# A change to a kernel

A Trainium2 kernel in raw Bass. Each change is traced through the code before it is run; then its result is given, and at the end why.

## The inputs

The reference program's inputs, by name, type and shape:

~~~text
x: float32 [2, 512, 128]
ctx_512: float32 [2, 77, 64]
L0_attn_Wqkv_w: float32 [128, 128]
L0_attn_Wqkv_b: float32 [128]
L0_attn_U: float32 [8, 32]
L0_attn_Wo_w: float32 [128, 128]
L0_xattn_Wq: float32 [128, 128]
L0_xattn_Wkv: float32 [256, 64]
L0_xattn_Wo: float32 [128, 128]
L0_ffn_w1: float32 [8, 352, 128]
L0_ffn_w2: float32 [8, 128, 352]
L0_ffn_w3: float32 [8, 352, 128]
L0_ffn_new_w1: float32 [1, 352, 128]
L0_ffn_new_w2: float32 [1, 128, 352]
L0_ffn_new_w3: float32 [1, 352, 128]
L0_ffn_gate_weight: float32 [8, 128]
L0_ffn_new_gate_weight: float32 [1, 128]
L0_ffn_gate_bias: float32 [1]
L1_attn_W_dt: float32 [128, 128]
L1_attn_b_dt: float32 [128]
L1_attn_W_B: float32 [16, 128]
L1_attn_W_C: float32 [16, 128]
L1_attn_D_param: float32 [128]
L1_attn_A_log: float32 [128, 16]
L1_attn_gamma: float32 [128]
L1_attn_beta: float32 [128]
L1_xattn_Wq: float32 [128, 128]
L1_xattn_bq: float32 [128]
L1_xattn_Wk: float32 [64, 128]
L1_xattn_bk: float32 [128]
L1_xattn_Wv: float32 [64, 128]
L1_xattn_bv: float32 [128]
L1_xattn_Wo: float32 [128, 128]
L1_xattn_bo: float32 [128]
L1_ffn_g1: float32 [128]
L1_ffn_g2: float32 [128]
L1_ffn_wq: float32 [128, 1024]
L1_ffn_wk: float32 [128, 256]
L1_ffn_wv: float32 [128, 256]
L1_ffn_wo: float32 [1024, 128]
L1_ffn_router_w: float32 [128, 8]
L1_ffn_router_b: float32 [8]
L1_ffn_w1: float32 [8, 128, 256]
L1_ffn_w2: float32 [8, 128, 256]
L1_ffn_w3: float32 [8, 256, 128]
L2_attn_WQ: float32 [128, 128]
L2_attn_bQ: float32 [128]
L2_attn_WK: float32 [128, 128]
L2_attn_bK: float32 [128]
L2_attn_WV: float32 [128, 128]
L2_attn_bV: float32 [128]
L2_attn_WO: float32 [128, 128]
L2_attn_bO: float32 [128]
L2_attn_WQr: float32 [8, 16]
L2_attn_WKr: float32 [8, 16]
L2_xattn_Wq: float32 [128, 1024]
L2_xattn_Wk: float32 [64, 1024]
L2_xattn_Wv: float32 [64, 1024]
L2_xattn_Wo: float32 [1024, 128]
L2_xattn_bo: float32 [128]
L2_ffn_router_weight: float32 [32, 128]
L2_ffn_router_bias: float32 [32]
L2_ffn_gate_w: float32 [32, 64, 128]
L2_ffn_up_w: float32 [32, 64, 128]
L2_ffn_down_w: float32 [32, 128, 64]
L2_ffn_shared_gate_w: float32 [128, 128]
L2_ffn_shared_up_w: float32 [128, 128]
L2_ffn_shared_down_w: float32 [128, 128]
L3_attn_proj: float32 [16, 8, 32]
L3_attn_w_qkv: float32 [384, 128]
L3_attn_w_out: float32 [128, 128]
L3_attn_b_out: float32 [128]
L3_attn_gamma: float32 [128]
L3_attn_beta: float32 [128]
L3_attn_w1: float32 [512, 128]
L3_attn_b1: float32 [512]
L3_attn_w2: float32 [128, 512]
L3_attn_b2: float32 [128]
L3_xattn_ln1_g: float32 [128]
L3_xattn_ln1_b: float32 [128]
L3_xattn_ln2_g: float32 [128]
L3_xattn_ln2_b: float32 [128]
L3_xattn_a1_wq: float32 [16, 128, 32]
L3_xattn_a1_wk: float32 [16, 128, 32]
L3_xattn_a1_wv: float32 [16, 128, 32]
L3_xattn_a1_li1_w: float32 [512, 128]
L3_xattn_a1_li1_b: float32 [128]
L3_xattn_a1_lnx_g: float32 [128]
L3_xattn_a1_lnx_b: float32 [128]
L3_xattn_a1_lny_g: float32 [128]
L3_xattn_a1_lny_b: float32 [128]
L3_xattn_a1_ln3_g: float32 [128]
L3_xattn_a1_ln3_b: float32 [128]
L3_xattn_a1_li2_w: float32 [128, 512]
L3_xattn_a1_li2_b: float32 [512]
L3_xattn_a1_li3_w: float32 [512, 128]
L3_xattn_a1_li3_b: float32 [128]
L3_xattn_a2_wq: float32 [16, 128, 32]
L3_xattn_a2_wk: float32 [16, 64, 32]
L3_xattn_a2_wv: float32 [16, 64, 32]
L3_xattn_a2_li1_w: float32 [512, 128]
L3_xattn_a2_li1_b: float32 [128]
L3_xattn_a2_lnx_g: float32 [128]
L3_xattn_a2_lnx_b: float32 [128]
L3_xattn_a2_lny_g: float32 [64]
L3_xattn_a2_lny_b: float32 [64]
L3_xattn_a2_ln3_g: float32 [128]
L3_xattn_a2_ln3_b: float32 [128]
L3_xattn_a2_li2_w: float32 [128, 512]
L3_xattn_a2_li2_b: float32 [512]
L3_xattn_a2_li3_w: float32 [512, 128]
L3_xattn_a2_li3_b: float32 [128]
L3_ffn_W_r: float32 [128, 128]
L3_ffn_W_k: float32 [128, 128]
L3_ffn_W_v: float32 [128, 128]
L3_ffn_mu_r: float32 [128]
L3_ffn_mu_k: float32 [128]
~~~

## The kernel

This version passes the check below. Parts that the changes do not touch are left out, as marked.

~~~python
import itertools
from collections import namedtuple
from contextlib import ExitStack
import numpy as np
import concourse.bass as bass
from concourse import mybir
from concourse.alu_op_type import AluOpType as ALU
ACT = mybir.ActivationFunctionType
F32 = mybir.dt.float32
BF16 = mybir.dt.bfloat16
U32 = mybir.dt.uint32
AX_X = mybir.AxisListType.X
P = 128
B, S = 2, 512
TOK = B * S
NT = TOK // P
ST = S // P
HEADS = 16
SK = 77
CTX = 64
# ... lines 21 to 24 left out
        self.sem, self.base, self.sent = sem, 0, 0
    def up(self, n=1):
        self.sent += n
        return self.sem
    def at(self, n):
        return self.base + n
def width(pack):
    return sum(cols for _, _, cols in MATRICES[pack])
# ... lines 33 to 39 left out
    def big1(self, a, n):
        return self.big[0][:, a:a + n]
    def big2(self, a, n):
        return self.big[1][:, a:a + n]
    def big3(self, a, n):
        return self.big[2][:, a:a + n]
    def m(self, name):
        return self.matrices[name]
    def row(self, name):
        i = row_names().index(name)
        return self.rows[:, i * P:(i + 1) * P]
    def col(self, name, n=1):
        at = 0
        for other, k in col_names():
            if other == name:
                return self.cols[:, at:at + n]
            at += k
        raise KeyError(name)
    def fetch(self, sp, pack):
        memory, at = self.memories[pack]
# ... lines 60 to 66 left out
    def await_loads(self, *packs):
        with self.nc.Block() as block:
            @block.sync
            def _(sp):
                for pack in packs:
                    sp.wait_ge(self.loaded[pack], 16)
def counter(c, name):
    if name not in c.counters:
        c.counters[name] = Signal(c.ctx.enter_context(c.nc.semaphore(name)))
    s = c.counters[name]
    s.base = s.sent
    return s
def seq(eng, step, ins):
    ins.then_inc(step.up(), 1)
    eng.wait_ge(step.sem, step.sent)
# ... lines 82 to 125 left out
def matmul_stream(c, units, load=None, beside=None):
    nc = c.nc
    product_ready, act_freed, dve_freed = counter(c, "product_ready"), counter(c, "act_freed"), counter(c, "dve_freed")
    dve_step = counter(c, "dve_step")
# ... lines 130 to 136 left out
    with nc.Block() as block:
# ... lines 138 to 140 left out
        def _(pe):
            for u, (products, _, _, _, _) in enumerate(units):
                if u >= 8:
                    who, n = freed[u - 8]
                    s = act_freed if who == "act" else dve_freed
                    pe.wait_ge(s.sem, s.at(n))
                for k, (lhsT, rhs) in enumerate(products):
                    last = nc.tensor.matmul(bank(u), lhsT, rhs, start=(k == 0), stop=(k == len(products) - 1))
                last.then_inc(product_ready.up(), 1)
        @block.scalar
        def _(act):
            for u, unit in enumerate(units):
                if unit[3] == "act":
                    act.wait_ge(product_ready.sem, product_ready.at(u + 1))
                    unit[4](act, bank(u)).then_inc(act_freed.up(), 1)
        @block.vector
        def _(dve):
            if beside:
                beside(dve, dve_step)
            for u, unit in enumerate(units):
                if unit[3] == "dve":
                    dve.wait_ge(product_ready.sem, product_ready.at(u + 1))
                    unit[4](dve, bank(u), dve_step).then_inc(dve_freed.up(), 1)
def act_copy(c, dst, bias=None, scale=1.0, func=None):
    def emit(act, bank):
        if bias is None and func is None and isinstance(scale, float):
            return c.nc.scalar.copy(dst, bank)
        return c.nc.scalar.activation(dst, bank, func or ACT.Identity, bias=0.0 if bias is None else bias, scale=scale)
    return emit
def dve_copy(c, dst, bias=None, row=None):
# ... lines 171 to 177 left out
def halves(c, products, rows, dst, bias=None, first="act"):
    other = "dve" if first == "act" else "act"
    out = []
    for half, who in ((0, first), (1, other)):
# ... lines 182 to 185 left out
Norm = namedtuple("Norm", "out eps rms second rows plain turned plain_turned", defaults=(1e-5, False, None, None, None, (), None))
Front = namedtuple("Front", "src dst bf make", defaults=(False, None))
def product_of(c, srcT, w, n=1):
    return lambda t: [(srcT[:, i, t * P:(t + 1) * P], w[:, i * P:(i + 1) * P]) for i in range(n)]
# ... lines 190 to 194 left out
    if b is None:
        return eng.tensor_scalar(dst, src, g, None, ALU.mult)
    return eng.tensor_scalar(dst, src, g, b, ALU.mult, ALU.add)
# ... lines 198 to 209 stand in the diff
        self.front_ready, self.front_act, self.front_dve, self.sum_ready, self.stats_ready, self.rstd_ready, self.shift_ready = (
            counter(c, name(x)) for x in ("front_ready", "front_act", "front_dve", "sum_ready", "stats_ready", "rstd_ready", "shift_ready"))
# ... lines 212 to 217 stand in the diff
        return range(half * ST, (half + 1) * ST)
    def front_bank(self, half):
        return (self.c.banks_bf if self.front.bf else self.c.bank)[self.FRONT[half]]
# ... lines 221 to 228 left out
    def add_up(self, pe, half):
        c = self.c
        for k, t in enumerate(self.tiles(half)):
            products = self.product(t)
            for i, (lhsT, rhs) in enumerate(products):
                last = c.nc.tensor.matmul(c.bank[self.SUM[half]][:, k * P:(k + 1) * P], lhsT, rhs, start=(i == 0), stop=(i == len(products) - 1))
            if k == ST - 1:
                last.then_inc(self.sum_ready.up(), 1)
            yield
    def pe_first(self, pe, heads_done=None):
        if heads_done:
            heads_done(pe, 0)
        if self.front:
            self.turn_front(pe, 0)
            yield
            pe.wait_ge(self.front_dve.sem, self.front_dve.at(1))
        yield from self.add_up(pe, 0)
    def leave(self):
        self.FRONT, self.TURNED = (4, 6), (0, None, 6, None)
        if not self.front:
            self.SUM = (2, 5)
        return self
    def front_second(self, pe):
        if self.front:
            self.turn_front(pe, 1)
    def product_second(self, pe):
        if self.front:
            pe.wait_ge(self.front_act.sem, self.front_act.at(1))
        yield from self.add_up(pe, 1)
    def leave_second(self, summed=False):
        self.begun, self.summed = True, summed
        self.TURNED = (self.TURNED[0], None, 6, None)
        return self
    def await_moved(self, eng, half):
        eng.wait_ge(self.moved.sem, self.moved.at(half + 1))
    def first_half(self, dve):
# ... lines 265 to 280 stand in the diff
            self.c.nc.scalar.copy(self.front.dst[:, S:2 * S], self.front_bank(1)[:, 0:S]).then_inc(self.front_act.up(), 1)
    def pe_rest(self, pe, heads_done=None):
        c, final = self.c, self.final
# ... lines 284 to 286 left out
        for _ in self.product_second(pe):
# ... lines 288 to 290 left out
        for half in range(2 if final.plain_turned is not None else 0):
# ... lines 292 to 296 left out
    def turn_pair(self, pe, pair):
        c = self.c
        pe.wait_ge(self.norm_ready.sem, self.norm_ready.at(pair + 1))
# ... lines 300 to 313 left out
    def turn_half(self, pe, half):
        c = self.c
        pe.wait_ge(self.norm_ready.sem, self.norm_ready.at(2 * half + 2))
        for k, t in enumerate(self.tiles(half)):
            last = c.nc.tensor.transpose(c.bank[self.TURNED[2 * half]][:, k * P:(k + 1) * P], self.final.out[:, t, :], c.ident[:])
        last.then_inc(self.turned_ready.up(2), 2)
    def move_half(self, act, half):
        scalar = self.c.nc.scalar
        act.wait_ge(self.turned_ready.sem, self.turned_ready.at(2 * half + 2))
        for dst, g, b in self.final.turned:
            d, src = dst[:, half * S:(half + 1) * S], self.c.bank[self.TURNED[2 * half]][:, :]
            if g is None:
                last = scalar.copy(d, src)
# ... lines 327 to 332 stand in the diff
        for k, t in enumerate(self.tiles(0)):
            last = c.nc.scalar.activation(s.plain[:, t, :], self.source(0, t), ACT.Identity, bias=c.shift[:, 0, k:k + 1],
                                          scale=c.both[:, 0, 0, k:k + 1])
# ... lines 336 to 351 left out
    def scale(self, i, t):
# ... lines 353 to 355 left out
    def own_sum(self, dve, half):
        vector, ts = self.c.nc.vector, slice(half * ST, (half + 1) * ST)
        dve.wait_ge(self.sum_ready.sem, self.sum_ready.at(half + 1))
        if self.weigh:
            seq(dve, self.step, self.weigh(dve, self.step, half, self.c.bank[self.SUM[half]]))
            return
        base = self.base if self.row is None else self.total
        psum = self.c.bank[self.SUM[half]].rearrange("p (t f) -> p t f", t=ST)
        seq(dve, self.step, vector.tensor_tensor(self.total[:, ts, :], psum, base[:, ts, :], ALU.add))
    def own_stats(self, dve, i, half):
        c, s, ts, step = self.c, self.steps[i], slice(half * ST, (half + 1) * ST), self.step
# ... lines 367 to 377 left out
        if s.second is None:
            vector.tensor_scalar(var, var, s.eps, None, ALU.add).then_inc(self.stats_ready.up(), 1)
# ... lines 380 to 383 left out
        if s.rows:
            for t in self.tiles(half):
                last = vector.scalar_tensor_tensor(out=s.out[:, t, :], in0=self.source(i, t), scalar=mv[:, t, 0:1], in1=s.rows[0],
                                                   op0=ALU.subtract, op1=ALU.mult)
            seq(dve, step, last)
# ... lines 389 to 395 stand in the diff
        for t in self.tiles(half):
            if s.rows:
                b = s.rows[1] if len(s.rows[1].shape) == 2 else s.rows[1][:, t, :]
# ... lines 399 to 404 left out
            if s is self.final and t % 2:
                last.then_inc(self.norm_ready.up(), 1)
        if s is not self.final:
            seq(dve, step, last)
    def dve_first(self, dve, heads_done=None):
# ... lines 410 to 412 left out
        if self.front:
            if self.front.make:
                if heads_done:
                    heads_done(dve, 0)
                self.front.make(dve, self.step, 0).then_inc(self.front_made.up(), 1)
            dve.wait_ge(self.front_ready.sem, self.front_ready.at(1))
            vector.tensor_copy(self.front.dst[:, 0:S], self.front_bank(0)[:, 0:S]).then_inc(self.front_dve.up(), 1)
    def dve_rest(self, dve, heads_done=None):
        c, final, n = self.c, self.final, len(self.steps)
        vector = c.nc.vector
        if self.front and self.front.make:
            if heads_done:
                heads_done(dve, 1)
            self.front.make(dve, self.step, 1).then_inc(self.front_made.up(), 1)
        for half in range(2):
# ... lines 428 to 441 left out
        if final.plain_turned is not None:
            dve.wait_ge(self.plain_turned.sem, self.plain_turned.at(2))
            vector.tensor_copy(final.plain_turned[:, S:2 * S], c.bank[self.FRONT[1]][:, :])
    def powers(self, pool):
# ... lines 446 to 454 stand in the diff
            power = c.nc.gpsimd.tensor_tensor(c.both[:, half], c.spread[:, half], c.minus_half[:, 0:2 * ST].rearrange("p (z t) -> p z t", z=2),
                                              ALU.pow)
        power.then_inc(self.rstd_ready.up(), 1)
    def act_rest(self, act):
        c, final = self.c, self.final
# ... lines 460 to 462 left out
        for i, s in enumerate(self.steps):
            for half in range(0 if s.plain is None else 1 if s is final else 2):
                shifts += 1
                act.wait_ge(self.shift_ready.sem, self.shift_ready.at(shifts))
                for k, t in enumerate(self.tiles(half)):
                    last = scalar.activation(s.plain[:, t, :], self.source(i, t), ACT.Identity, bias=c.shift[:, half, k:k + 1],
                                             scale=c.both[:, half, 0, k:k + 1])
# ... lines 470 to 475 left out
        if self.store is not None:
            for half in range(2):
                ts = slice(half * ST, (half + 1) * ST)
                act.wait_ge(self.norm_ready.sem, self.norm_ready.at(2 * half + 2))
                act.dma_start(self.store[:, ts, :], final.out[:, ts, :]).then_inc(c.stored, 16)
            act.wait_ge(c.stored, 32)
def norms(c, *args, load=None, **kwargs):
    own = Norms(c, *args, **kwargs)
# ... lines 484 to 487 left out
        def _(pe):
            for _ in own.pe_first(pe):
                pass
            own.pe_rest(pe)
        @block.vector
        def _(dve):
            own.dve_first(dve)
            own.dve_rest(dve)
        @block.gpsimd
        def _(pool):
            own.powers(pool)
        @block.scalar
        def _(act):
            own.act_rest(act)
def row_attention(c, key_tiles, dk, queries, keys, vop, scale, Y, mask=None, projections=(), needs=None, finish=None, defer=False,
# ... lines 503 to 508 left out
        early = late = 0
    HB = 2 if dk == 64 else 4
    W = P // HB
    turned = dk == 8
# ... lines 513 to 518 left out
    units = [(j, tl) for tl in ([list(range(ST))] if packed else [[t] for t in range(ST)]) for j in range(HB)]
# ... lines 520 to 537 left out
     projected, project_free, dve_step, added, den_ready, den_moved, ones_ready) = (counter(c, n) for n in (
         "ring_ready", "ring_free", "negmax_ready", "score_ready", "exp_ready", "value_ready", "out_moved", "inverse_ready",
         "masked_ready", "cleared", "room_cleared", "projected", "project_free", "dve_step", "added", "den_ready", "den_moved", "ones_ready"))
# ... lines 541 to 563 left out
    def place(g):
        b, k = groups[g]
        return Y[:, k, b * S:(b + 1) * S]
    project_banks = [4 + n % 2 if n < early else 2 + n % 4 for n in range(len(projections))]
    def project_bank(n):
        _, rows, cols = projections[n][:3]
        return c.bank[project_banks[n]][0:rows, 0:cols]
    def project(pe, n):
        products, _, _, _, after = projections[n]
# ... lines 573 to 587 left out
        rows = slice(W * j, W * j + W)
# ... lines 589 to 725 left out
        bank = RING[n % NR]
# ... lines 727 to 746 left out
        seq(dve, dve_step, nc.vector.scalar_tensor_tensor(out=hi, in0=m, scalar=-2.0, in1=m, op0=ALU.mult, op1=ALU.add))
# ... lines 748 to 768 left out
        rc = c.RC[:, s % 2]
# ... lines 770 to 776 left out
    def normalise(dve, g):
        n = next(emptied)
        dve.wait_ge(ring_ready.sem, ring_ready.at(n + 1))
        nc.vector.tensor_tensor(place(g), place(g), RING[n % NR][:, :], ALU.mult).then_inc(ring_free.up(), 1)
    def move_out(act, g):
        s = g // per_batch
        act.wait_ge(value_ready.sem, value_ready.at((g + 1) * nkt))
        if added_up:
            nc.scalar.copy(place(g), OV[:, :]).then_inc(out_moved.up(), 1)
# ... lines 786 to 791 left out
        last = nc.scalar.copy(place(g), OV[:, :])
# ... lines 793 to 800 left out
    with nc.Block() as block:
        @block.tensor
        def _(pe):
            for pack in loads:
                pe.wait_ge(c.loaded[pack], 16)
            if prior:
# ... lines 807 to 814 left out
                if not prior.begun:
                    prior.turn_half(pe, 0)
                    prior.await_moved(pe, 0)
# ... lines 818 to 828 left out
            if projections:
                pe.wait_ge(project_free.sem, project_free.at(len(projections)))
# ... lines 831 to 866 left out
        def _(act):
            if prior:
                prior.move_front(act)
            for n, (_, _, _, empty, _) in enumerate(projections):
# ... lines 871 to 876 stand in the diff
            for r in range(R + 3):
                if ended(r - 2) is not None:
                    move_out(act, ended(r - 2))
# ... lines 880 to 884 left out
                for pair in range(r * pairs, (r + 1) * pairs):
# ... lines 886 to 890 left out
                    nc.scalar.activation(E[pair % NEP][0:size, :, n0:S], SC[pair % 2][0:size, :, n0:S], ACT.Exp,
                                         scale=scale).then_inc(exp_ready.up(), 1)
# ... lines 893 to 895 left out
        def _(dve):
# ... lines 897 to 908 left out
            if turned and prior:
                prior.await_moved(dve, 1)
# ... lines 911 to 935 left out
        def _(pool):
            if turned:
                nc.gpsimd.memset(c.RW, 0.0).then_inc(room_cleared.up(), 1)
# ... lines 939 to 947 stand in the diff
                if i == 0:
                    continue
                pool.wait_ge(exp_ready.sem, exp_ready.at(r + 1))
                if i == 1:
# ... lines 952 to 955 left out
                    nc.gpsimd.tensor_tensor(total[:, :, first:], whole[:, :, first:], w[:, :, first:], ALU.add).then_inc(added.up(), 1)
                else:
                    pool.wait_ge(added.sem, added.at(g * (nkt - 1) + i - 1))
                    nc.gpsimd.tensor_tensor(total[:, :, first:], total[:, :, first:], w[:, :, first:], ALU.add).then_inc(added.up(), 1)
# ... lines 960 to 977 left out
        last = vector.tensor_scalar(t1[:, t, :], src[:, t, :], r7[:, t:t + 1], 7.0, ALU.mult, ALU.mult)
# ... lines 979 to 982 left out
def begin(c, x_loaded, vectors_loaded, load):
# ... lines 984 to 991 left out
    step, pool_step = counter(c, "dve_step"), counter(c, "pool_step")
    w = c.memories["first"][0][:, 0:2 * P].rearrange("p (z m) -> p z m", z=2)
    rows, thr, diag = c.small[:, 0:2], c.small[:, 2:6].rearrange("p (s z) -> p s z", s=2), c.XN[:, 0:2, :]
# ... lines 995 to 998 left out
    Q, K = heads_8(c, S)
    K = K.rearrange("p k t -> p (k t)")
# ... lines 1001 to 1021 left out
    with nc.Block() as block:
        block.sync(load)
        @block.gpsimd
        def _(pool):
# ... lines 1026 to 1037 left out
            for b in range(B):
                rotate(nc.gpsimd, pool_step, c.XN, slice(b * ST, (b + 1) * ST), cos, sin, False, c.big1).then_inc(queries_rotated.up(), 1)
# ... lines 1040 to 1168 left out
def tiles_of(c, w, src, dst, k, half, bias=None, after=None):
    d = dst[:, k, half * S:(half + 1) * S]
    return ([(w[:, k * P:(k + 1) * P], src[:, half * S:(half + 1) * S])], P, S, act_copy(c, d, bias=bias), after)
def context_tile(c, w, src, dst, k, bias=None):
    return ([(w[:, k * P:(k + 1) * P], src)], P, B * SK, act_copy(c, dst[:, k], bias=bias), None)
def natural(c, srcT, w, dst, width, row=None):
    n = srcT.shape[1]
    products = [(srcT, w)] + ([] if row is None else [(c.ones[0:1, 0:n], row[0:1])])
    return (products, n, w.shape[1], lambda act, bank: c.nc.scalar.copy(dst, bank.rearrange("p (h d) -> p h d", d=width)), None)
def heads_8(c, klen):
    Q = c.big1(0, 4 * TOK).rearrange("p (k t) -> p k t", k=4)
    K = c.big1(4 * TOK, 4 * B * klen).rearrange("p (k t) -> p k t", k=4)
    return Q, K
def attention_8(c, key_tiles, scale, chunked=False, **kwargs):
    single = len(key_tiles) == 1
    klen = sum(key_tiles)
    Q, K = heads_8(c, klen)
# ... lines 1186 to 1202 left out
        def _(pe):
            nc.tensor.matmul(c.bank[0][:, 0:P], aT, bT, start=True, stop=True).then_inc(product_ready.up(), 1)
        @block.vector
        def _(dve):
            dve.wait_ge(product_ready.sem, product_ready.at(1))
            wide = lambda ap: ap.rearrange("p (k j d) -> p k j d", k=4, j=4)
            nc.vector.tensor_tensor(wide(dst)[:, :, :, 0:8], wide(c.bank[0][:, 0:P]), wide(c.m("same_head")), ALU.mult)
# ... lines 1210 to 1212 left out
    Q, K = heads_8(c, S)
    projections = [tiles_of(c, c.headmat, c.q32[:, 0], Q, k, half) for half in range(2) for k in range(4)]
# ... lines 1215 to 1229 left out
        def _(pool):
            c.nc.gpsimd.memset(ap, value)
def cross_attention_8(c, wq, wk, wv, wo, bq, bk, bv, bo, norm, **kwargs):
    ctxT = c.m("ctxT")[0:CTX]
    Q, K = heads_8(c, SK)
    v = c.VH[0:SK, 0:B * HEADS * 9].rearrange("p (b h e) -> p b h e", b=B, e=9)
    col = lambda bias, k: None if bias is None else bias[:, k:k + 1]
    projections = [context_tile(c, wk, ctxT, K, k, bias=c.ninth[:] if bk is None else col(bk, k)) for k in range(4)]
    projections += [natural(c, ctxT[:, b * SK:(b + 1) * SK], wv, v[:, b, :, 0:8], 8, row=bv) for b in range(B)]
    projections += [tiles_of(c, wq, c.XT, Q, k, b, bias=col(bq, k)) for b in range(B) for k in range(4)]
    needs = {(b, k): 7 + 4 * b + k for b in range(B) for k in range(4)}
# ... lines 1241 to 1245 left out
    return Norms(c, turned_back(c, c.outT), [step], base, sums=(7, 3), turned=(7, None, 6, None), fronts=(7, 4))
def moe(c, srcT, router, E, parts, picks, fill, mix, outT, routing, prior, own, loads=(), context=None, pass_on=None, load=()):
# ... lines 1248 to 1253 left out
    steps = [(half, k) for half in range(2) for k in range(n)]
    N, LAG = len(steps), 10
# ... lines 1256 to 1261 left out
    plain = own.final.plain is not None
# ... lines 1263 to 1273 left out
            def _(sp):
                sp.wait_ge(hidden_used.sem, hidden_used.at(N))
                for pack in load:
                    c.fetch(sp, pack)
        @block.tensor
        def _(pe):
            def up(s):
                half, k = steps[s]
                w1, w3, _, _ = parts[k]
                m = w1.shape[1]
                x = srcT[:, half * S:(half + 1) * S]
                if s >= 2:
                    pe.wait_ge(multiplied.sem, multiplied.at(s - 1))
                nc.tensor.matmul(G[s % 2][0:m, :], w1, x, start=True, stop=True).then_inc(gate_ready.up(), 1)
                nc.tensor.matmul(U[s % 2][0:m, :], w3, x, start=True, stop=True).then_inc(gate_ready.up(), 1)
# ... lines 1289 to 1500 left out
        last = nc.vector.max(c.top_v[:, t, :], values[:, t, 0:E])
# ... lines 1502 to 1504 left out
        last = nc.vector.max_index(c.top_i[:, t, :], c.top_v[:, t, :], values[:, t, 0:E])
# ... lines 1506 to 1511 left out
    nc, step = c.nc, counter(c, "dve_step")
# ... lines 1513 to 1523 left out
        mine, other, total, inverse = sel[:, ts], oh[:, ts], c.small8[:, 0, ts], c.small8[:, 1, ts]
# ... lines 1525 to 1540 left out
    w1, w3, w2 = c.m("w1T"), c.m("w3T"), c.m("w2T")
# ... lines 1542 to 1545 left out
        first, last = a // L0HID, (a + m - 1) // L0HID
        place = ("expert", first) if first == last else ("piece", i)
# ... lines 1548 to 1550 left out
        prior, experts_norm(c, Norm(c.XN, second=1e-5, plain=c.X, turned=[(c.xnT, c.col("L1_attn_gamma"), c.col("L1_attn_beta"))],
                                    plain_turned=c.XT), c.X), loads=["moe0"], load=["moe1", "turned"])
def layer1_scan(c):
    nc = c.nc
    vector, scalar = nc.vector, nc.scalar
    N = 16
# ... lines 1557 to 1564 left out
    step, act_step = counter(c, "dve_step"), counter(c, "act_step")
    (dt_made, bc_made, weights_ready, diag_ready, pick_made, abs_ready, dt_read, neg_ready, soft_ready, bc_dve, bc_act, part_off, dt_ready, in_ready,
     driven, a_ready, decay_used, ch_ready, summed) = (counter(c, n) for n in (
         "dt_made", "bc_made", "weights_ready", "diag_ready", "pick_made", "abs_ready", "dt_read", "neg_ready", "soft_ready", "bc_dve", "bc_act",
         "part_off", "dt_ready", "in_ready", "driven", "a_ready", "decay_used", "ch_ready", "sum_done"))
    own = Norms(c, None, [Norm(c.X, turned=[(c.XT, None, None)])], c.X, sums=(6, 7), turned=(6, None, None, None)).leave_second(True)
    zs = [slice(z * S, (z + 1) * S) for z in range(2)]
    steps = [(n, z) for z in range(2) for n in range(N)]
# ... lines 1573 to 1695 left out
        def _(pool):
            nc.gpsimd.tensor_copy(weights[:, :, 0:N], c.m("L1_WBT").unsqueeze(1).broadcast_to([P, 3, N]))
            nc.gpsimd.tensor_copy(weights[:, :, N:2 * N], c.m("L1_WCT").unsqueeze(1).broadcast_to([P, 3, N])).then_inc(weights_ready.up(), 1)
            nc.gpsimd.tensor_copy(pick, c.pick_id[:].unsqueeze(2).broadcast_to([96, 2 * N, P])).then_inc(pick_made.up(), 1)
            own.power(pool, 0, 0)
    return own
def heads_natural(c, srcT, w, cols, V, width, tiles=NT):
    units = []
# ... lines 1704 to 1718 left out
    V = c.VH[:, 0:NT * 4 * 64].rearrange("p (t h e) -> p t h e", t=NT, h=4)
    product_ready, terms_ready, sum_ready = (counter(c, n) for n in ("product_ready", "terms_ready", "sum_ready"))
    K = c.big3(4 * TOK, 2 * TOK).rearrange("p (k t) -> p k t", k=2)
# ... lines 1722 to 1726 left out
        def _(pe):
            for s, (w, ws, _, kk, b) in enumerate(jobs):
                if s >= 4:
                    pe.wait_ge(terms_ready.sem, terms_ready.at(s - 3))
                x = nT[:, b * S:(b + 1) * S]
                nc.tensor.matmul(c.bank[2 * (s % 4)][:, :], c.m(w)[:, kk * P:(kk + 1) * P], x, start=True, stop=True)
                nc.tensor.matmul(c.bank[2 * (s % 4) + 1][:, :], c.m(ws)[:, kk * P:(kk + 1) * P], x, start=True, stop=True).then_inc(
                    product_ready.up(), 1)
        @block.vector
        def _(dve):
            for s, (_, _, dst, kk, b) in enumerate(jobs):
                dve.wait_ge(product_ready.sem, product_ready.at(s + 1))
                nc.vector.tensor_tensor(dst[:, kk, b * S:(b + 1) * S], c.bank[2 * (s % 4)][:, :], c.m("cos"), ALU.mult)
                if s >= 2:
                    dve.wait_ge(sum_ready.sem, sum_ready.at(s - 1))
                nc.vector.tensor_tensor(tmp[:, s % 2, :], c.bank[2 * (s % 4) + 1][:, :], c.m("sin"), ALU.mult).then_inc(terms_ready.up(), 1)
        @block.gpsimd
        def _(pool):
            for s, (_, _, dst, kk, b) in enumerate(jobs):
                d = dst[:, kk, b * S:(b + 1) * S]
                pool.wait_ge(terms_ready.sem, terms_ready.at(s + 1))
                nc.gpsimd.tensor_tensor(d, d, tmp[:, s % 2, :], ALU.add).then_inc(sum_ready.up(), 1)
        @block.sync
        def _(sp):
            sp.wait_ge(terms_ready.sem, terms_ready.at(J))
            c.fetch(sp, "l2x")
    hT = c.big2(0, TOK)
    prior = row_attention(c, [P] * ST, 64, lambda b, k: y[:, k, b * S:(b + 1) * S], lambda b, k: K[:, k % 2, b * S:(b + 1) * S],
                  lambda b, h, i: V[:, b * ST + i, h % 4, 0:64], 0.125, y, mask="causal",
                  projections=[natural(c, nT[:, t * P:(t + 1) * P], c.m("wv"), V[:, t], 64) for t in range(NT)], defer=True,
                  finish=lambda: Norms(c, product_of(c, y, c.m("wo"), 8), [Norm(c.XN, eps=1e-6, rms=True, turned=[(hT, c.col("L1_ffn_g2"), None)])],
                                       c.X))
# ... lines 1759 to 1894 left out
class ContextNorm:
# ... lines 1896 to 1904 left out
    def pe(self, pe, piece):
        tensor, ones = self.c.nc.tensor, self.c.ones
        if piece == 0:
            tensor.matmul(self.mean, ones[0:CTX, 0:CTX], self.ctxT, start=True, stop=True).then_inc(self.mean_ready.up(), 1)
# ... lines 1909 to 1919 left out
    def dve(self, dve, piece):
# ... lines 1921 to 1925 left out
        elif piece == 2:
            dve.wait_ge(self.var_ready.sem, self.var_ready.at(1))
            vector.tensor_scalar(r, self.var, 1.0 / CTX, 1e-5, ALU.mult, ALU.add).then_inc(self.sq_ready.up(), 1)
# ... lines 1929 to 1937 left out
    def pool(self, pool):
        pool.wait_ge(self.sq_ready.sem, self.sq_ready.at(2))
        self.c.nc.gpsimd.tensor_tensor(self.r, self.r, self.c.minus_half[0:SK, 0:B], ALU.pow).then_inc(self.r_ready.up(), 1)
def layer2_moe(c, prior):
# ... lines 1942 to 1955 left out
    def choose(dve, parts_cleared, tiles):
# ... lines 1957 to 1981 left out
        mine, other, total, inverse = sel[:, ts], tmp[:, ts], c.small8[:, 0, ts], c.small8[:, 1, ts]
# ... lines 1983 to 2000 left out
    for i in range(E // 2):
        parts.append((c.m("gateT")[:, i * P:(i + 1) * P], c.m("upT")[:, i * P:(i + 1) * P], c.m("downT")[:, i * P:(i + 1) * P], i))
# ... lines 2003 to 2018 stand in the diff
    qT, kT = c.big1(0, TOK), c.big1(TOK, TOK)
    qf = c.big3(0, 4 * TOK).rearrange("p (k t) -> p k t", k=4)
    kf = c.big3(4 * TOK, 4 * TOK).rearrange("p (t f) -> p t f", t=NT)
    V = c.VH[:, 0:NT * 4 * 33].rearrange("p (t h e) -> p t h e", t=NT, h=4)
    tmp = c.big2(0, 2 * TOK).rearrange("p (z t) -> p z t", z=4)
    kv = c.big2(2 * TOK, 4 * B * 36).rearrange("p (k b e) -> p k b e", k=4, b=B)
    w = c.m("L3_wqkvT")
    fill(c, V[:, :, :, 32], 1.0)
    units = halves(c, lambda half: [(w[:, 0:P], c.XT[:, half * S:(half + 1) * S])], P, qT)
# ... lines 2028 to 2035 left out
        def _(pe):
            for s, (who, i, half) in enumerate(jobs):
                if s >= 4:
                    pe.wait_ge(f_ready.sem, f_ready.at(s - 3))
                if who == "q":
                    last = nc.tensor.matmul(c.bank[s % 4][:, :], proj[:, i * P:(i + 1) * P], qT[:, half * S:(half + 1) * S], start=True, stop=True)
                else:
                    last = nc.tensor.matmul(c.bank[s % 4][:, :], kT[:, i * P:(i + 1) * P], proj, start=True, stop=True)
                last.then_inc(z_ready.up(), 1)
# ... lines 2045 to 2058 left out
        def _(act):
            for s in range(len(jobs)):
                act.wait_ge(low_ready.sem, low_ready.at(s + 1))
                nc.scalar.activation(tmp[:, s % 4, :], tmp[:, s % 4, :], ACT.Exp).then_inc(e_ready.up(), 1)
    def kv_emit(j, b):
        def emit(dve, bank, step):
            mask = c.m("block_kv")
            nc.vector.tensor_tensor(kv[:, j, b, 0:32], bank[:, 0:32], mask[:, 0:32], ALU.mult)
            return nc.vector.tensor_tensor(kv[:, j, b, 32:36], bank[:, 32:33].broadcast_to([P, 4]), mask[:, 32:36], ALU.mult)
# ... lines 2068 to 2108 stand in the diff
    y = c.big2(0, 4 * TOK).rearrange("p (k t) -> p k t", k=4)
    xn, yn, x3T = c.xnT3, c.ynT3, c.big3(6 * TOK, TOK)
    for a in (1, 2):
        A = f"{L}a{a}_"
        wq, wk, wv = c.m(f"a{a}_wq"), c.m(f"a{a}_wk"), c.m(f"a{a}_wv")
        klen = S if a == 1 else SK
        Q = c.big1(0, 4 * TOK).rearrange("p (k t) -> p k t", k=4)
        K = c.big1(4 * TOK, 4 * B * klen).rearrange("p (k t) -> p k t", k=4)
        if a == 1:
            V = c.VH[:, 0:NT * HEADS * 32].rearrange("p (t h e) -> p t h e", t=NT, h=HEADS)
# ... lines 2119 to 2140 stand in the diff
            others = [x[:], c.row(A + "li3_b").unsqueeze(1).broadcast_to([P, NT, P])] + ([] if a == 1 else [c.X[:]])
            for other in others:
                seq(dve, step, nc.vector.tensor_tensor(c.total[:], c.total[:], other, ALU.add))
        if a == 1:
            B2 = f"{L}a2_"
            steps = [Norm(x, rows=(c.row(L + "ln2_g"), c.row(L + "ln2_b"))),
# ... lines 2147 to 2153 stand in the diff
    r, k2 = c.big1(3 * TOK, TOK), c.big1(4 * TOK, TOK)
    one_minus = c.small[:, 4:6]
    with nc.Block() as block:
# ... lines 2157 to 2174 left out
    units = []
# ... lines 2176 to 2183 left out
def decoder(nc, dram, out_dram):
    with ExitStack() as ctx:
# ... lines 2186 to 2266 left out
        def load(sp):
            sp.dma_start(c.X[:], x_in).then_inc(x_loaded, 16)
            for pack in ("const", "first"):
                c.fetch(sp, pack)
            sp.dma_start(c.rows[:], dram["rows"].partition_broadcast(P)).then_inc(vectors_loaded, 16)
# ... lines 2272 to 2275 left out
            sp.wait_ge(c.loaded["early"], 16)
        begin(c, x_loaded, vectors_loaded, load)
        left = layer0_attention(c)
        left = cross_attention_8(c, c.m("L0x_WqT"), c.m("L0x_WkT"), c.m("L0x_WvT"), c.m("L0x_WoT"), None, None, None, None,
                                 Norm(c.X, turned=[(c.XT, None, None)]), prior=left, defer=True)
        layer0_moe(c, left)
        left = layer1_scan(c)
        cross_attention_8(c, c.m("L1x_Wq"), c.m("L1x_Wk"), c.m("L1x_Wv"), c.m("L1x_Wo"), c.col("L1_xattn_bq", 4), c.col("L1_xattn_bk", 4),
                          c.row("L1_xattn_bv"), c.row("L1_xattn_bo"),
                          Norm(c.XN, second=1e-6, plain=c.X, turned=[(c.nT, c.col("L1_ffn_g1"), None)]), prior=left, loads=["moe1", "turned"])
        block_product(c, c.m("L2_WQrT")[0:16], c.m("L2_WKrT")[0:16], c.headmat)
        left = layer1_ffn(c)
# ... lines 2288 to 2296 stand in the diff
    pos = np.arange(S, dtype=np.float32)
    inv4 = (1.0 / 10000.0 ** (np.arange(4, dtype=np.float32) / np.float32(4))).astype(np.float32)
    tile_pos = pos.reshape(ST, P).T
# ... lines 2300 to 2411 left out
~~~

## The check

Each version is built for the chip and then run in the instruction-level simulator with its race detector on. The run must end, and the outputs must be finite and agree with the reference within bounds. A version can fail by a data race, a semaphore race, a deadlock, NaN or inf, wrong values, a read of memory that it has not written, or a refusal by the build. The simulator fills memory that was never written with NaN and refuses most reads of bytes that still belong to an earlier tile. The race detector takes semaphore waits and drains, with what follows from them, as order. Queue order serves between TensorE's matmuls and transposes, except in the row-tile case below; on another engine it does not order a compute instruction's write after an earlier compute instruction's read, whatever the distance. It also counts as data races, when nothing orders them, two engines on one PSUM bank and 32-partition quadrant, reads included; two matmuls from different row tiles of one tiling mode into one bank and quadrant; and two Pool instructions in which different Q7 cores both read or both write the same 16 partitions, the cores being counted from each operand's start partition. A wait on an engine's compute instruction covers its earlier compute instructions. Most reads of SBUF or PSUM bytes last written under another tensor's name are refused, padding included.

## Change 1, to the kernel above

~~~diff
--- before.py
+++ after.py
@@ -198,12 +198,12 @@
 class Norms:
     SUM, FRONT, TURNED = (2, 3), (4, 5), (0, 1, 6, 7)
     def __init__(self, c, product, steps, base=None, row=None, total=None, front=None, weigh=None, store=None, sums=None,
-                 turned=None, fronts=None):
+                 turned=None, fronts=None, by_halves=False):
         self.c, self.product, self.steps, self.front, self.weigh, self.store = c, product, steps, front, weigh, store
         self.base, self.row, self.total = base, row, c.total if total is None else total
         self.final = steps[-1]
         self.SUM, self.TURNED, self.FRONT = sums or self.SUM, turned or self.TURNED, fronts or self.FRONT
-        self.begun = self.summed = False
+        self.by_halves, self.begun, self.summed = by_halves, False, False
         c.norms_made += 1
         name = lambda x: f"{x}_{c.norms_made % 2}"
         self.front_made, self.moved = counter(c, name("front_made")), counter(c, name("turned_moved"))
@@ -212,6 +212,8 @@
         self.norm_ready, self.turned_ready, self.plain_act, self.plain_dve, self.plain_turned = (counter(c, name(x)) for x in (
             "norm_ready", "turned_ready", "plain_act", "plain_dve", "plain_turned"))
         self.step = counter(c, name("norm_step"))
+    def place(self, i, half):
+        return half * len(self.steps) + i if self.by_halves else 2 * i + half
     def source(self, i, t):
         return (self.steps[i - 1].out if i else self.total)[:, t, :]
     def tiles(self, half):
@@ -265,16 +267,20 @@
         if self.front and self.front.make:
             self.front.make(dve, self.step, 1).then_inc(self.front_made.up(), 1)
         self.own_sum(dve, 0)
-        self.own_stats(dve, 0, 0)
-        if self.front:
-            self.own_sum(dve, 1)
-        self.own_norm(dve, 0, 0)
+        for i, s in enumerate(self.steps):
+            self.own_stats(dve, i, 0)
+            if s is self.final and (self.front or self.by_halves):
+                self.own_sum(dve, 1)
+            self.own_norm(dve, i, 0)
     def second_half(self, dve):
-        if not self.front and not self.summed:
+        if not self.front and not self.by_halves and not self.summed:
             self.own_sum(dve, 1)
         self.own_stats(dve, 0, 1)
         yield
-        self.own_norm(dve, 0, 1)
+        for i in range(len(self.steps)):
+            if i:
+                self.own_stats(dve, i, 1)
+            self.own_norm(dve, i, 1)
     def move_front(self, act):
         if self.front:
             act.wait_ge(self.front_ready.sem, self.front_ready.at(2))
@@ -327,6 +333,14 @@
             else:
                 last = scalar.activation(d, src, ACT.Identity, bias=0.0 if b is None else b, scale=g)
         last.then_inc(self.moved.up(), 1)
+    def plain_step(self, act, half):
+        c = self.c
+        for i, s in enumerate(self.steps[:-1]):
+            if s.plain is not None:
+                act.wait_ge(self.shift_ready.sem, self.shift_ready.at(half + 1))
+                for k, t in enumerate(self.tiles(half)):
+                    c.nc.scalar.activation(s.plain[:, t, :], self.source(i, t), ACT.Identity, bias=c.shift[:, half, k:k + 1],
+                                           scale=c.both[:, half, 0, k:k + 1])
     def plain_first(self, act):
         c, s = self.c, self.final
         act.wait_ge(self.shift_ready.sem, self.shift_ready.at(1))
@@ -389,7 +403,7 @@
     def own_norm(self, dve, i, half):
         c, s, step = self.c, self.steps[i], self.step
         vector, mv = c.nc.vector, c.mv
-        dve.wait_ge(self.rstd_ready.sem, self.rstd_ready.at(2 * i + half + 1))
+        dve.wait_ge(self.rstd_ready.sem, self.rstd_ready.at(self.place(i, half) + 1))
         if s.plain is not None and (half == 0 or s is not self.final):
             vector.scalar_tensor_tensor(out=c.shift[:, half, :], in0=mv[:, half * ST:(half + 1) * ST, 0], scalar=-1.0,
                                         in1=c.both[:, half, 0, :], op0=ALU.mult, op1=ALU.mult).then_inc(self.shift_ready.up(), 1)
@@ -446,9 +460,12 @@
         for i in range(len(self.steps)):
             for half in range(2):
                 self.power(pool, i, half)
+    def powers_of(self, pool, half):
+        for i in range(len(self.steps)):
+            self.power(pool, i, half)
     def power(self, pool, i, half):
         c, ts = self.c, slice(half * ST, (half + 1) * ST)
-        pool.wait_ge(self.stats_ready.sem, self.stats_ready.at(2 * i + half + 1))
+        pool.wait_ge(self.stats_ready.sem, self.stats_ready.at(self.place(i, half) + 1))
         if self.steps[i].second is None:
             power = c.nc.gpsimd.tensor_tensor(c.rstd[:, ts], c.mv[:, ts, 1], c.minus_half[:, 0:ST], ALU.pow)
         else:
@@ -871,6 +888,7 @@
                 if prior and n == early and not prior.begun:
                     prior.move_half(act, 0)
                 if prior and n == late:
+                    prior.plain_step(act, 1)
                     prior.move_half(act, 1)
                 act.wait_ge(projected.sem, projected.at(n + 1))
                 empty(act, project_bank(n)).then_inc(project_free.up(), 1)
@@ -939,9 +957,9 @@
             if ones is not None:
                 nc.gpsimd.memset(ones, 1.0).then_inc(ones_ready.up(), 1)
             if prior and not prior.begun:
-                prior.power(pool, 0, 0)
+                prior.powers_of(pool, 0)
             if prior:
-                prior.power(pool, 0, 1)
+                prior.powers_of(pool, 1)
             for r in range(R if added_up else 0):
                 g, i = r // nkt, r % nkt
                 w, first, total = E[r % NEP], start(i), c.added
@@ -2003,16 +2021,75 @@
     moe(c, c.XT[:], c.m("L2_routerT"), E, parts, [owners[:, i * P:(i + 1) * P] for i in range(E // 2)], fill, "silu", c.outT[:],
         Routing(score, choose, lambda pe, half: None, lambda pool: None), prior, experts_norm(c, Norm(c.X, turned=[(c.XT, None, None)]), c.X), loads=["moe2", "l3"], context=ContextNorm(c, "L3_xattn_a2_"),
         load=["l3x"])
-def feed_forward(c, srcT, w1, b1, w2, total, steps, beside=None):
+def ff_norm(c, w2, base, steps):
     h = c.big1(4 * TOK, 4 * TOK).rearrange("p (k t) -> p k t", k=4)
-    units = []
-    for k in range(4):
-        for half in range(2):
-            d = h[:, k, half * S:(half + 1) * S]
-            units.append(([(w1[:, k * P:(k + 1) * P], srcT[:, half * S:(half + 1) * S])], P, S, "act",
-                          act_copy(c, d, bias=b1[:, k:k + 1], func=ACT.Gelu)))
-    matmul_stream(c, units, beside=beside)
-    norms(c, product_of(c, h, w2, 4), steps, total, total=total)
+    return Norms(c, product_of(c, h, w2, 4), steps, base, total=base, sums=(2, 3), turned=(4, None, 6, None), by_halves=True)
+def feed_forward(c, prior, srcT, w1, b1, own, beside):
+    nc = c.nc
+    h = c.big1(4 * TOK, 4 * TOK).rearrange("p (k t) -> p k t", k=4)
+    units = [(half, k) for half in range(2) for k in range(4)]
+    up_ready, h_ready, step = counter(c, "up_ready"), counter(c, "h_ready"), counter(c, "dve_step")
+    banks = [c.bank[1], c.bank[7]]
+    with nc.Block() as block:
+        @block.tensor
+        def _(pe):
+            def up(half):
+                for u in range(4 * half, 4 * half + 4):
+                    if u >= 2:
+                        pe.wait_ge(h_ready.sem, h_ready.at(u - 1))
+                    k = units[u][1]
+                    nc.tensor.matmul(banks[u % 2][:, :], w1[:, k * P:(k + 1) * P], srcT[:, half * S:(half + 1) * S], start=True, stop=True).then_inc(
+                        up_ready.up(), 1)
+            prior.front_second(pe)
+            product = prior.product_second(pe)
+            for _ in range(ST if prior.front else ST - 1):
+                next(product)
+            prior.turn_half(pe, 0)
+            for _ in product:
+                pass
+            prior.await_moved(pe, 0)
+            up(0)
+            prior.turn_half(pe, 1)
+            pe.wait_ge(h_ready.sem, h_ready.at(4))
+            for _ in own.add_up(pe, 0):
+                pass
+            prior.await_moved(pe, 1)
+            up(1)
+            pe.wait_ge(h_ready.sem, h_ready.at(8))
+            for _ in own.add_up(pe, 1):
+                pass
+            for half in range(1 if own.begun else 2):
+                own.turn_half(pe, half)
+        @block.scalar
+        def _(act):
+            prior.move_front(act)
+            for half in range(2):
+                prior.move_half(act, half)
+                for u in range(4 * half, 4 * half + 4):
+                    k = units[u][1]
+                    act.wait_ge(up_ready.sem, up_ready.at(u + 1))
+                    nc.scalar.activation(h[:, k, half * S:(half + 1) * S], banks[u % 2][:, :], ACT.Gelu, bias=b1[:, k:k + 1], scale=1.0).then_inc(
+                        h_ready.up(), 1)
+            for half in range(1 if own.begun else 2):
+                own.plain_step(act, half)
+                own.move_half(act, half)
+        @block.vector
+        def _(dve):
+            prior.first_half(dve)
+            for _ in prior.second_half(dve):
+                pass
+            dve.wait_ge(prior.norm_ready.sem, prior.norm_ready.at(4))
+            beside(dve, step)
+            own.first_half(dve)
+            if not own.begun:
+                for _ in own.second_half(dve):
+                    pass
+        @block.gpsimd
+        def _(pool):
+            for half in range(2):
+                prior.powers_of(pool, half)
+            for half in range(1 if own.begun else 2):
+                own.powers_of(pool, half)
 def layer3_attention(c):
     nc = c.nc
     step = counter(c, "dve_step")
@@ -2068,41 +2145,49 @@
         return emit
     matmul_stream(c, [([(kf[:, b * ST + t, j * P:(j + 1) * P], V[:, b * ST + t, j, :]) for t in range(ST)], P, 33, "dve", kv_emit(j, b))
                       for j in range(4) for b in range(B)])
-    attn_ready = counter(c, "attn_ready")
+    attn_ready, y_ready = counter(c, "attn_ready"), counter(c, "y_ready")
+    x1T = c.big3(0, TOK)
+    prior = Norms(c, product_of(c, c.yT8, c.m("L3_woutT")), [Norm(c.XN, turned=[(x1T, c.col("L3_attn_gamma"), c.col("L3_attn_beta"))])],
+                  c.X, row=c.row("L3_attn_b_out"), front=Front(c.Y8, c.yT8[:, 0])).leave()
+    banks = [c.bank[i] for i in (0, 1, 3, 5, 6, 7)]
     Y = c.Y8f.rearrange("p (t j h d) -> p t j h d", t=NT, j=4, h=4)
     rc = c.big2(3 * TOK - 256, 128).rearrange("p (t j h) -> p t j h", t=NT, j=4)
     with nc.Block() as block:
         @block.tensor
         def _(pe):
             for t in range(NT):
+                if t >= 6:
+                    pe.wait_ge(y_ready.sem, y_ready.at(t - 5))
                 for j in range(4):
-                    last = nc.tensor.matmul(c.bank[t % 8][:, j * 36:(j + 1) * 36], qf[:, j, t * P:(t + 1) * P], kv[:, j, t // ST, :], start=True, stop=True)
+                    last = nc.tensor.matmul(banks[t % 6][:, j * 36:(j + 1) * 36], qf[:, j, t * P:(t + 1) * P], kv[:, j, t // ST, :], start=True, stop=True)
                 last.then_inc(attn_ready.up(), 1)
+            for _ in prior.pe_first(pe, lambda pe, b: pe.wait_ge(y_ready.sem, y_ready.at((b + 1) * ST))):
+                pass
         @block.vector
         def _(dve):
             for t in range(NT):
                 dve.wait_ge(attn_ready.sem, attn_ready.at(t + 1))
-                a = c.bank[t % 8][:, 0:144].rearrange("p (j e) -> p j e", j=4)
+                a = banks[t % 6][:, 0:144].rearrange("p (j e) -> p j e", j=4)
                 seq(dve, step, nc.vector.tensor_scalar(rc[:, t], a[:, :, 32:36], 1e-8, None, ALU.add))
                 seq(dve, step, nc.vector.reciprocal(rc[:, t], rc[:, t]))
                 nc.vector.tensor_tensor(Y[:, t], a[:, :, 0:32].rearrange("p j (h d) -> p j h d", h=4),
-                                        rc[:, t].unsqueeze(3).broadcast_to([P, 4, 4, 8]), ALU.mult)
-    x1T = c.big3(0, TOK)
-    norms(c, product_of(c, c.yT8, c.m("L3_woutT")), [Norm(c.XN, turned=[(x1T, c.col("L3_attn_gamma"), c.col("L3_attn_beta"))])],
-          c.X, row=c.row("L3_attn_b_out"), front=Front(c.Y8, c.yT8[:, 0]))
+                                        rc[:, t].unsqueeze(3).broadcast_to([P, 4, 4, 8]), ALU.mult).then_inc(y_ready.up(), 1)
+            prior.dve_first(dve)
     every = lambda name: c.row(name).unsqueeze(1).broadcast_to([P, NT, P])
     def beside(dve, step):
         seq(dve, step, nc.vector.tensor_tensor(c.XN[:], c.XN[:], every("L3_attn_gamma"), ALU.mult))
         seq(dve, step, nc.vector.tensor_tensor(c.XN[:], c.XN[:], every("L3_attn_beta"), ALU.add))
-        nc.vector.tensor_tensor(c.XN[:], c.XN[:], every("L3_attn_b2"), ALU.add)
         nc.vector.tensor_tensor(c.total[:], c.X[:], every("L3_attn_beta"), ALU.add)
+        seq(dve, step, nc.vector.tensor_tensor(c.XN[:], c.XN[:], every("L3_attn_b2"), ALU.add))
     A = "L3_xattn_a1_"
-    feed_forward(c, x1T, c.m("L3_w1T"), c.col("L3_attn_b1", 4), c.m("L3_w2T"), c.XN,
-                 [Norm(c.XN, rows=(c.row("L3_attn_gamma"), c.total)),
+    own = ff_norm(c, c.m("L3_w2T"), c.XN, [
+                  Norm(c.XN, rows=(c.row("L3_attn_gamma"), c.total)),
                   Norm(c.x3, second=1e-5, rows=(c.row("L3_xattn_ln1_g"), c.row("L3_xattn_ln1_b")), plain=c.X),
-                  Norm(c.total, turned=[(c.xnT3, c.col(A + "lnx_g"), c.col(A + "lnx_b")), (c.ynT3, c.col(A + "lny_g"), c.col(A + "lny_b"))])],
-                 beside=beside)
-def layer3_xattn(c):
+                  Norm(c.total, turned=[(c.xnT3, c.col(A + "lnx_g"), c.col(A + "lnx_b")), (c.ynT3, c.col(A + "lny_g"), c.col(A + "lny_b"))])])
+    own.leave_second(True)
+    feed_forward(c, prior, x1T, c.m("L3_w1T"), c.col("L3_attn_b1", 4), own, beside)
+    return own
+def layer3_xattn(c, prior):
     nc = c.nc
     x = c.x3
     L = "L3_xattn_"
@@ -2119,22 +2204,24 @@
         else:
             V = c.VH[0:SK, 0:B * HEADS * 32].rearrange("p (t h e) -> p t h e", t=B, h=HEADS)
         projections, needs = [], {}
+        if a == 2:
+            projections += [context_tile(c, wk[0:CTX], c.ctxnT[:], K, kk) for kk in range(4)]
+            projections += [natural(c, c.ctxnT[:, b * SK:(b + 1) * SK], wv[0:CTX, :], V[:, b], 32) for b in range(B)]
         for b in range(B):
             for kk in range(4):
                 if a == 1:
                     projections.append(tiles_of(c, wk, yn, K, kk, b))
-                elif b == 0:
-                    projections.append(context_tile(c, wk[0:CTX], c.ctxnT[:], K, kk))
                 projections.append(tiles_of(c, wq, xn, Q, kk, b))
                 needs[b, kk] = len(projections)
             if a == 1:
                 projections += [natural(c, yn[:, t * P:(t + 1) * P], wv, V[:, t], 32) for t in range(b * ST, (b + 1) * ST)]
-            else:
-                projections.append(natural(c, c.ctxnT[:, b * SK:(b + 1) * SK], wv[0:CTX, :], V[:, b], 32))
-        row_attention(c, [P] * ST if a == 1 else [SK], 32, lambda b, k: Q[:, k, b * S:(b + 1) * S],
+            if b == 0:
+                late = len(projections)
+        left = row_attention(c, [P] * ST if a == 1 else [SK], 32, lambda b, k: Q[:, k, b * S:(b + 1) * S],
                       lambda b, k: K[:, k, b * klen:(b + 1) * klen],
                       (lambda b, h, i: V[:, b * ST + i, h, :]) if a == 1 else (lambda b, h, i: V[:, b, h, :]),
-                      32.0 ** -0.5, y, mask="future" if a == 1 else None, projections=projections, needs=needs,
+                      32.0 ** -0.5, y, mask="future" if a == 1 else None, projections=projections, needs=needs, defer=True,
+                      prior=prior, early=late, late=late, loads=["l3x"] if a == 1 else [],
                       finish=lambda: Norms(c, product_of(c, y, c.m(f"a{a}_li1"), 4),
                                            [Norm(c.XN, turned=[(x3T, c.col(A + "ln3_g"), c.col(A + "ln3_b"))])], x, row=c.row(A + "li1_b")))
         def beside(dve, step):
@@ -2147,7 +2234,10 @@
                      Norm(c.XN, turned=[(xn, c.col(B2 + "lnx_g"), c.col(B2 + "lnx_b"))])]
         else:
             steps = [Norm(c.X, turned=[(c.XT, None, None)])]
-        feed_forward(c, x3T, c.m(f"a{a}_li2"), c.col(A + "li2_b", 4), c.m(f"a{a}_li3"), c.total, steps, beside=beside)
+        prior = ff_norm(c, c.m(f"a{a}_li3"), c.total, steps)
+        if a == 1:
+            prior.leave_second(True)
+        feed_forward(c, left, x3T, c.m(f"a{a}_li2"), c.col(A + "li2_b", 4), prior, beside)
 def layer3_ffn(c, out_dram):
     nc, step = c.nc, counter(c, "dve_step")
     xp, xr, xk = c.big1(0, TOK), c.big1(TOK, TOK), c.big1(2 * TOK, TOK)
@@ -2288,9 +2378,8 @@
         left = layer2_attention(c, left)
         left = layer2_cross(c, left)
         layer2_moe(c, left)
-        layer3_attention(c)
-        c.await_loads("l3x")
-        layer3_xattn(c)
+        left = layer3_attention(c)
+        layer3_xattn(c, left)
         layer3_ffn(c, out_dram)
 def constants():
     p, f = np.arange(P)[:, None], np.arange(P)[None, :]
~~~

### Trace

1. Hunks in order.
 - `Norms` gains `by_halves` and `place`. `first_half`/`second_half` loop over the steps.
 - `plain_step` is new (ScalarE, writes `s.plain`, waits `shift_ready`).
 - `own_norm` and `power` index `rstd_ready`/`stats_ready` through `place`. `powers_of` is new.
 - `row_attention` calls `plain_step(act, 1)` and `powers_of`.
 - `feed_forward` is rewritten as one block joining `prior` and `own`: banks 1 and 7 for the up products, semaphores `up_ready`, `h_ready`, `dve_step`.
 - The attention tail of `layer3_attention` uses banks 0, 1, 3, 5, 6, 7 and `y_ready`, and now opens `prior`. Its `beside` is reordered.
 - `layer3_xattn` takes `prior`, reorders its projections, defers its norms and loads `l3x`.
 - `decoder` passes the norms on.

2. `place`: do old users keep their values? With `by_halves` False it returns `2 * i + half`, as before. With three steps and True, half 0 gives 0, 1, 2 and half 1 gives 3, 4, 5. `powers_of(pool, 0)` then `powers_of(pool, 1)` visits the same sequence. DVE raises `stats_ready` in that order too: `first_half` runs i = 0, 1, 2 and `second_half` runs i = 0, 1, 2. The counts agree.

3. `first_half` for a one-step norm with a front: `own_sum(0)`, `own_stats(0,0)`, `own_sum(1)`, `own_norm(0,0)`, the same sequence as removed. For one step without a front, `own_sum(1)` stays in `second_half`. `plain_step` loops over `self.steps[:-1]`, which is empty for one-step norms, so the visible one-step layer 0 to 2 users issue nothing extra on ScalarE.

4. Attention tail in `layer3_attention`. Tiles 0..5 use banks 0, 1, 3, 5, 6, 7. Tile 6 returns to bank 0 after `y_ready.at(1)` and tile 7 to bank 1 after `y_ready.at(2)`. `y_ready` rides on the last DVE read of that bank, and a wait on it covers the earlier DVE reads. `prior` uses `leave()`: FRONT (4, 6), TURNED (0, None, 6, None), and SUM stays (2, 3) because a front exists. In this block `pe_first` writes front bank 4 and sum bank 2, neither in the tail's list. It waits `y_ready.at(4)` before turning half 0. That closes the bank question here.

5. Does the new `feed_forward` block hang on its first use, with `prior.front` set? PE runs `front_second`, then four `next(product)`. The first waits `front_act.at(1)`, which ScalarE raises in `move_front`; the fourth puts `sum_ready` at 2. DVE's `first_half` needs exactly 2 before `own_norm(0,0)`, so `norm_ready` reaches 2 and `turn_half(pe, 0)` goes on. ScalarE moves half 0, `up(0)` writes banks 1, 7, 1, 7, and units 2 and 3 wait `h_ready` 1 and 2. `turn_half(pe, 1)` needs `norm_ready` 4, which DVE reaches without PE help beyond `sum_ready` 2. `own.add_up(pe, 0)` follows `h_ready` 4. `up(1)` follows `moved` 2, and `own.add_up(pe, 1)` follows `h_ready` 8. In the three-step `first_half`, DVE's `own_sum(1)` waits for that second sum, and PE reaches it before `own.turn_half(pe, 0)`. No cycle appears.

6. Banks in that block: `own` sums go to 2 and 3, last read by `prior`'s `own_sum` on DVE. PE has passed `moved` for half 0 before bank 2 and for half 1 before bank 3, and those follow DVE's norms. `own` turns half 0 into bank 4, away from 2, 3, 1, 7. Bank 6 was read by `move_front` and is rewritten by `turn_half(pe, 1)` after `front_act`. These close.

7. Now the SBUF operands across engines. `prior`'s final step in layer 3 is `Norm(c.XN, turned=[(x1T, ...)])`, so `final.out` is `c.XN`. PE reads it:
 `pe.wait_ge(self.norm_ready.sem, self.norm_ready.at(2 * half + 2))`
 `tensor.transpose(c.bank[self.TURNED[2 * half]]..., self.final.out[:, t, :], c.ident[:])`
 For half 1 this is tiles 4..7, released at `norm_ready` 4.

8. DVE's next work after `second_half` is `dve.wait_ge(prior.norm_ready.sem, prior.norm_ready.at(4))` and then `beside(dve, step)`. The first instruction of that `beside` is
 `tensor_tensor(c.XN[:], c.XN[:], every("L3_attn_gamma"), ALU.mult)`,
 an in-place write of all eight tiles of `c.XN`. Does any wait place this write after the transposes? `norm_ready` is raised by DVE itself in `own_norm`, so the wait orders only DVE's own results. It releases PE and DVE at the same value, 4.

9. Is there another edge from PE to DVE? The transposes raise `turned_ready`, awaited by ScalarE in `move_half`; ScalarE then raises `moved`, awaited by PE. DVE awaits neither in this block. What DVE awaited earlier was `sum_ready` 2, from products issued before either transpose, and `rstd_ready` from Pool, which depends on `stats_ready` from DVE. None follows a transpose. So even half 0's transposes are unordered with this write. DVE's next PE-dependent wait is `own_sum(0)`, after `beside`.

10. Could the removed structure have supplied this order? Formerly `norms(...)` ran in its own block, including `pe_rest`, and `beside` ran in the following `matmul_stream` block, so the block's end stood between. That boundary is gone. The engines are independent processors and synchronise only through semaphores, as the Trainium skill's architecture page states. This is a write after an unfinished read on two engines.

11. Can values turn wrong as well? PE at `norm_ready` 4 may have `up(0)` still ahead of `turn_half(pe, 1)`: `prior.await_moved(pe, 0)` and four up products with waits on GELU precede it. DVE meanwhile multiplies `c.XN` by gamma. Transposes of half 1 may thus read altered rows, on top of the unordered access.

12. Remaining places, briefly. In `layer3_xattn` the printed part of `beside` adds into `c.total`; the lines before it are left out, so whether it also writes `c.XN` is not settled. `h` at `big1(4 * TOK, 4 * TOK)` has one producer, ScalarE, under `h_ready`. The `l3x` load goes through `loads`, with PE waiting `c.loaded[pack]`.

13. Weighing: the layers before layer 3 run as before, and no printed wait cycle exists. The first fault met is in the first `feed_forward`: PE's transposes read `c.XN` while DVE's `beside` rewrites it, with no semaphore path from PE to DVE. It does not depend on the schedule, since the order is simply absent. Wrong values would be a consequence, so a data race is the forecast.

Verdict before the run: it fails with a data race (chance of passing: 4 in 100).

### Result

The version failed with a data race.

~~~text
RaceCondition: Single-core race (core 0)
WRITE(normed) without proper synchronization with prior op READ(normed) which is PE instruction #4119, but this WRITE is only synchronized with PE instructions through #4118.
Prior Instruction I-12757 :  PE Matmult wait:S[norm_ready_1]>=22 out=[dt.float32@banks_set:[[4096, 128], [1, 128]]] in=[dt.float32@ident_set:[[128, 128], [1, 128]], dt.float32@normed_set:[[1024, 128], [1, 128]]] start_tensor_calc=True stop_tensor_calc=True is_transpose=True tile_size=(128, 128) tile_position=(0, 0) 
Current Instruction I-12894 : DVE TensorTensor wait:S[norm_ready_1]>=24 out=[dt.float32@normed_set:[[1024, 128], [1, 1024]]] in=[dt.float32@normed_set:[[1024, 128], [1, 1024]], dt.float32@rows_set+896:[[2304, 128], [0, 8], [1, 128]]] op=AluOpType.mult  update:S[dve_step]++1
~~~

## Trying a fix

Steps 8 and 9 found this. The WRITE(normed) is DVE's `beside` multiply, waiting `norm_ready_1` >= 24; the READ is PE's half-0 transpose #4119, waiting >= 22. DVE is ordered with PE only through #4118. This repair makes DVE wait for both halves' transposes; `turned_ready` at 4 says exactly that.

~~~diff
--- before.py
+++ after.py
@@ -2080,4 +2080,5 @@
                 pass
             dve.wait_ge(prior.norm_ready.sem, prior.norm_ready.at(4))
+            dve.wait_ge(prior.turned_ready.sem, prior.turned_ready.at(4))
             beside(dve, step)
             own.first_half(dve)
~~~

`turn_half` raises `turned_ready` by 2 per half, so 4 follows all eight transposes. The kept `norm_ready` wait still orders DVE's own results. Up to the second transposes PE needs ScalarE's moves and GELU but nothing from `beside`, so no cycle forms. All three uses run both halves of `prior` in this block, so the count is reached. The remaining risk is a second race hidden so far, for instance in left-out lines of `row_attention`. Chance of passing: 77 in 100.

The patched version passed the check.

The pass confirms that the order of the transposes before `beside` was missing; the patched version was not run on a chip. It cures the fault. It gives up the overlap of `beside` with `up(0)` and with the first two of its GELUs; the last two may still run beside it, since `turn_half(pe, 1)` stands before the wait for `h_ready` 4. It also applies to all three uses of `feed_forward`, though only the first needs it for this fault: the `beside` of the other two writes only `c.total`, while their `prior`'s transposes read `c.XN`. The same wait inside `layer3_attention`'s `beside` would limit it to that use.

## Why change 1 failed

The rule that decides is that engines are ordered only by semaphores, as the Trainium skill's architecture overview says, so a wait on a semaphore that the waiting engine raises itself orders no other engine's reads.

Before the change these lines were protected because the write stood in a `matmul_stream` block, after the block of `norms` that held the transposes.

A chip would be exposed: half 1's transposes queue behind `up(0)` and its GELU waits, while DVE may already be rewriting `c.XN`.

The trace in hindsight. The forecast was right. Step 9 decided it: it lists DVE's earlier waits, finds none that follows a transpose, and includes half 0, the half that the message names. Steps 7 and 8 set up the pair correctly.

Step 3's remark on one step without a front holds only where `by_halves` is False: the one-step `ff_norm` of layer 3 takes `own_sum(1)` in `first_half`. Step 10's ordering by the block's end rests on `Block` behaviour that is not printed, though the earlier kernel passed.

Step 12 is false where it says that lines of the other `beside` are left out. Its `def` is line 2140, the last line of a hunk, and `others` follows at line 2141, so it is printed whole and does not write `c.XN`. The pass of the patched version does bear out steps 4 to 6 for the simulator: no bank conflict and no deadlock. Step 11's altered values were not shown, as the run stopped at the race.

To carry over. When separate blocks are merged into one, check each write against the other engines' accesses to that buffer: a wait on a semaphore that only the writer raises does not show that those accesses have finished.
